# A change to a kernel

A Trainium2 kernel in raw Bass. Each change is traced through the code before it is run; then its result is given, and at the end why.

## The inputs

From the reference program:

~~~python
kernel_name = 'mk_dlrm_tower_d1_rec_r8_f150d3'
~~~

The reference program's inputs, by name, type and shape:

~~~text
dense_ctx: float32 [512, 16]
ids: int32 [512, 39]
tbl_0: float32 [12500, 16]
tbl_1: float32 [125000, 16]
tbl_2: float32 [1250, 16]
tbl_3: float32 [1000, 16]
tbl_4: float32 [1250, 16]
tbl_5: float32 [1000, 16]
tbl_6: float32 [12500, 16]
tbl_7: float32 [1250, 16]
tbl_8: float32 [1250, 16]
tbl_9: float32 [125000, 16]
tbl_10: float32 [1250, 16]
tbl_11: float32 [1000, 16]
tbl_12: float32 [125000, 16]
tbl_13: float32 [12500, 16]
tbl_14: float32 [125000, 16]
tbl_15: float32 [1250, 16]
tbl_16: float32 [125000, 16]
tbl_17: float32 [125000, 16]
tbl_18: float32 [1000, 16]
tbl_19: float32 [1000, 16]
tbl_20: float32 [125000, 16]
tbl_21: float32 [1000, 16]
tbl_22: float32 [1250, 16]
tbl_23: float32 [1250, 16]
tbl_24: float32 [125000, 16]
tbl_25: float32 [125000, 16]
tbl_26: float32 [1250, 16]
tbl_27: float32 [125000, 16]
tbl_28: float32 [1250, 16]
tbl_29: float32 [125000, 16]
tbl_30: float32 [1250, 16]
tbl_31: float32 [12500, 16]
tbl_32: float32 [12500, 16]
tbl_33: float32 [1250, 16]
tbl_34: float32 [1000, 16]
tbl_35: float32 [125000, 16]
tbl_36: float32 [1250, 16]
tbl_37: float32 [1250, 16]
tbl_38: float32 [12500, 16]
W_top1: float32 [272, 512]
b_top1: float32 [512]
W_top2: float32 [512, 256]
b_top2: float32 [256]
W_top3: float32 [256, 1]
L0_rec_W0: float32 [1521, 128]
L0_rec_W1: float32 [2496, 128]
L0_rec_W2: float32 [2496, 128]
L0_rec_b0: float32 [128]
L0_rec_b1: float32 [128]
L0_rec_b2: float32 [128]
~~~

## The kernel

This version passes the check below.

~~~python
from contextlib import ExitStack
import numpy as np
import concourse.bass as bass
from concourse import mybir
F32 = mybir.dt.float32
I32 = mybir.dt.int32
ALU = mybir.AluOpType
ACT = mybir.ActivationFunctionType
AX = mybir.AxisListType
B, F, D = 512, 39, 16
S = 128
G = S // 2
CB = 32
N = CB * D
CH = B // CB
FG = 128 // CB
NG = -(-F // FG)
LAST = (F - (NG - 1) * FG) * CB
WRAP_G = 5
XROWS = F + WRAP_G * FG
R = F // 2 + 1
P0 = 3 * F
T0 = -(-R // 3)
K0_LAST = (R - 3 * (T0 - 1)) * F
T1 = -(-F // 2)
K1_LAST = (F - 2 * (T1 - 1)) * G
T1_LO = T1 // 2
GT = 4
RING = 3
H1, H2 = 512, 256
ZD = 2 * S
DC = 16
TILES = [T0, T1, T1]
KLAST = [K0_LAST, K1_LAST, K1_LAST]
GROUPS = [-(-t // GT) for t in TILES]
PER_CHUNK = sum(GROUPS)
def first_group(layer, c):
    lead = GROUPS[0] + GROUPS[1] + GROUPS[0]
    if layer == 1:
        return c * PER_CHUNK + GROUPS[0]
    if layer == 2:
        if isinstance(c, int) and c == CH - 1:
            return CH * PER_CHUNK - GROUPS[2]
        return c * PER_CHUNK + lead
    if isinstance(c, int) and c == 0:
        return 0
    return c * PER_CHUNK + lead - PER_CHUNK - GROUPS[0]
def run_steps(eng, step):
    step(0, 0, 0)
    step(1, 0, 0)
    step(0, 1, 1)
    with eng.Fori(0, CH - 2, 2) as c0:
        for u in range(2):
            step(2, c0 + u, u)
            step(1, c0 + (u + 1), (u + 1) % 2)
            step(0, c0 + (u + 2), u)
    step(2, CH - 2, 0)
    step(1, CH - 1, 1)
    step(2, CH - 1, 1)
def group_slot(layer, par, gi):
    base = first_group(layer, par + 2)
    return (base + gi) % RING
assert PER_CHUNK % RING == 0 and CH % 2 == 0
def build(nc, tables, ids, offs, dense, w0a, w0b, w1, w2, wt1, wt2, cols, out):
    with ExitStack() as ctx:
        def sb(name, shape, dt=F32):
            return ctx.enter_context(nc.sbuf_tensor(name, shape, dt))
        def psum(name, shape):
            return ctx.enter_context(nc.psum_tensor(name, shape, F32))
        def sem(name):
            return ctx.enter_context(nc.semaphore(name))
        xt = nc.dram_tensor("xt_scratch", (CH, XROWS, N), F32, kind="Internal").ap()
        ids_sb = sb("ids_sb", [128, CH * NG], I32)
        offs_sb = sb("offs_sb", [128, NG], I32)
        idx_sb = sb("idx_sb", [128, 2, NG], I32)
        gath = sb("gath", [128, 2, NG, D])
        w0_sb = sb("w0_sb", [128, T0, S])
        w0b_sb = sb("w0b_sb", [128, T0, S])
        w1_sb = sb("w1_sb", [128, T1, S])
        w2_sb = sb("w2_sb", [128, T1, S])
        w_sb = [w0_sb, w1_sb, w2_sb]
        cols_sb = sb("cols_sb", [128, 3 + H1 // 128 + 2 * (H2 // 128)])
        bias = cols_sb[:, 0:3]
        bt1_sb = cols_sb[:, 3:3 + H1 // 128]
        bt2_sb = cols_sb[:, 3 + H1 // 128:3 + (H1 + H2) // 128]
        wt3_sb = cols_sb[:, 3 + (H1 + H2) // 128:3 + (H1 + 2 * H2) // 128]
        base = sb("base", [128, 2, N])
        rot = sb("rot", [128, 2, T0, N])
        xrep = sb("xrep", [128, 2, T1, N])
        z = sb("z", [128, RING, GT, N])
        h = sb("h", [128, 2, N])
        direct = sb("direct", [128, 3, N])
        zt = sb("zt", [128, 4, B])
        wt1_sb = sb("wt1_sb", [128, 4, H1])
        wt2_sb = sb("wt2_sb", [128, H1 // 128, H2])
        m1 = z[:, 0, 0:H1 // 128, :]
        m2 = z[:, 1, 0:H2 // 128, :]
        y_sb = sb("y_sb", [1, B])
        acc = [psum(f"acc{i}", [128, N]) for i in range(3)]
        pm = [psum(f"pm{i}", [128, B]) for i in range(H1 // 128)]
        s_ids = sem("s_ids")
        s_idx = sem("s_idx")
        s_w0 = sem("s_w0")
        s_w0zero = sem("s_w0zero")
        s_w0fold = sem("s_w0fold")
        s_w = [None, sem("s_w1"), sem("s_w2")]
        s_cols = sem("s_cols")
        s_wt = sem("s_wt")
        s_gathered = [sem(f"s_gathered{i}") for i in range(2)]
        s_stored = [sem(f"s_stored{i}") for i in range(2)]
        s_rot = [sem(f"s_rot{i}") for i in range(2)]
        s_xlo = [sem(f"s_xlo{i}") for i in range(2)]
        s_xhi = [sem(f"s_xhi{i}") for i in range(2)]
        s_zready = sem("s_zready")
        s_zused = sem("s_zused")
        s_hready = [None, sem("s_hready1"), sem("s_hready2")]
        s_evac = [sem(f"s_evac{i}") for i in range(3)]
        s_summed = [sem(f"s_summed{i}") for i in range(3)]
        s_m1 = sem("s_m1")
        s_m1r = sem("s_m1r")
        s_m2 = sem("s_m2")
        s_m2r = sem("s_m2r")
        s_y = sem("s_y")
        s_yc = sem("s_yc")
        s_out = sem("s_out")
        block = ctx.enter_context(nc.Block())
        @block.gpsimd
        def _(pool):
            pool.wait_ge(s_ids, 32)
            nc.gpsimd.memset(w0b_sb[0:64, 0, :], 0.0).then_inc(s_w0zero, 1)
            def gather(c, slot):
                nc.gpsimd.tensor_tensor(idx_sb[:, slot, :], ids_sb[:, bass.ds(c * NG, NG)], offs_sb[:, :],
                                        ALU.add).then_inc(s_idx, 1)
                pool.wait_ge(s_idx, c + 1)
                pool.nop(nofuse=True)
                for j in range(NG):
                    p = 128 if j < NG - 1 else LAST
                    nc.gpsimd.indirect_dma_start(
                        gath[0:p, slot, j, :], None, tables,
                        bass.IndirectOffsetOnAxis(ap=idx_sb[0:p, slot, j:j + 1], axis=0),
                    ).then_inc(s_gathered[slot], 16)
            gather(0, 0)
            gather(1, 1)
            with pool.Fori(1, CH // 2) as i:
                for u in range(2):
                    pool.wait_ge(s_stored[u], i * 48)
                    gather(i * 2 + u, u)
        @block.sync
        def _(sp):
            sp.dma_start(ids_sb[:, :], ids).then_inc(s_ids, 16)
            sp.dma_start(offs_sb[:, :], offs).then_inc(s_ids, 16)
            def store(c, slot, n):
                sp.wait_ge(s_gathered[slot], n * (16 * NG))
                g = gath[:, slot, :, :]
                m = (NG - 1) * FG
                sp.dma_start(xt[c, 0:m, :].rearrange("(j q) (b d) -> (q b) j d", q=FG, d=D),
                             g[:, 0:NG - 1, :]).then_inc(s_stored[slot], 16)
                sp.dma_start(xt[c, m:F, :].rearrange("q (b d) -> (q b) d", d=D),
                             g[0:LAST, NG - 1, :]).then_inc(s_stored[slot], 16)
                sp.dma_start(xt[c, F:XROWS, :].rearrange("(j q) (b d) -> (q b) j d", q=FG, d=D),
                             g[:, 0:WRAP_G, :]).then_inc(s_stored[slot], 16)
            def fields(c, first, dims):
                return bass.AP(tensor=xt.tensor, offset=c * (XROWS * N) + first * N,
                               ap=[[n * N, count] for n, count in dims] + [[1, N]])
            def load_rot(c, slot):
                for j in range(3):
                    nt = (R - j + 2) // 3
                    sp.dma_start(base[j * F:(j + 1) * F, slot, :], fields(c, 0, [[1, F]])).then_inc(s_rot[slot], 16)
                    sp.dma_start(rot[j * F:(j + 1) * F, slot, 0:nt, :],
                                 fields(c, j, [[1, F], [3, nt]])).then_inc(s_rot[slot], 16)
            def load_x(c, slot, lo):
                t0, t1 = (0, T1_LO) if lo else (T1_LO, T1)
                for half in range(2):
                    tn = t1 if half == 0 or t1 < T1 else (F // 2)
                    sp.dma_start(xrep[half * G:(half + 1) * G, slot, t0:tn, :],
                                 fields(c, 2 * t0 + half, [[0, G], [2, tn - t0]])
                                 ).then_inc((s_xlo if lo else s_xhi)[slot], 16)
            store(0, 0, 1)
            store(1, 1, 1)
            sp.dma_start(w0_sb[0:P0, 0:T0 - 1, :], w0a[0:P0 * (T0 - 1), :].rearrange("(t p) s -> p t s", p=P0)
                         ).then_inc(s_w0, 16)
            sp.dma_start(w0_sb[0:K0_LAST, T0 - 1, :], w0a[P0 * (T0 - 1):, :]).then_inc(s_w0, 16)
            sp.wait_ge(s_w0zero, 1)
            sp.dma_start(w0b_sb[F:P0, 0, :], w0b[0:2 * F, :]).then_inc(s_w0, 16)
            sp.dma_start(w0b_sb[0:P0, 1:T0 - 1, :],
                         w0b[2 * F:2 * F + P0 * (T0 - 2), :].rearrange("(t p) s -> p t s", p=P0)
                         ).then_inc(s_w0, 16)
            sp.dma_start(w0b_sb[0:K0_LAST, T0 - 1, :], w0b[2 * F + P0 * (T0 - 2):, :]).then_inc(s_w0, 16)
            for l, w in ((1, w1), (2, w2)):
                full = (T1 - 1) * 128
                sp.dma_start(w_sb[l][:, 0:T1 - 1, :], w[0:full, :].rearrange("(t p) s -> p t s", p=128)
                             ).then_inc(s_w[l], 16)
                sp.dma_start(w_sb[l][0:K1_LAST, T1 - 1, :], w[full:, :]).then_inc(s_w[l], 16)
                if l == 1:
                    sp.dma_start(cols_sb[:, :], cols).then_inc(s_cols, 16)
                    for u in range(2):
                        sp.wait_ge(s_stored[u], 48)
                        load_rot(u, u)
                        load_x(u, u, True)
                        load_x(u, u, False)
            sp.dma_start(wt1_sb[G:128, 0, :], wt1[0:G, :]).then_inc(s_wt, 16)
            sp.dma_start(wt1_sb[G:128, 1, :], wt1[G:2 * G, :]).then_inc(s_wt, 16)
            sp.dma_start(wt1_sb[:, 2, :], wt1[2 * G:ZD, :]).then_inc(s_wt, 16)
            sp.dma_start(wt1_sb[0:DC, 3, :], wt1[ZD:ZD + DC, :]).then_inc(s_wt, 16)
            sp.dma_start(zt[0:DC, 3, :], dense).then_inc(s_wt, 16)
            sp.dma_start(wt2_sb[:, :, :], wt2.rearrange("(k p) n -> p k n", p=128)).then_inc(s_wt, 16)
            with sp.Fori(1, CH // 2) as i:
                for u in range(2):
                    c = i * 2 + u
                    store(c, u, i + 1)
                    sp.wait_ge(s_stored[u], i * 48 + 48)
                    sp.wait_ge(s_zready, first_group(1, c - 2))
                    load_rot(c, u)
                    sp.wait_ge(s_zready, first_group(2, c - 2) + (T1_LO - 1) // GT + 1)
                    load_x(c, u, True)
                    sp.wait_ge(s_zready, first_group(2, c - 2) + GROUPS[2])
                    load_x(c, u, False)
            sp.wait_ge(s_yc, 1)
            sp.dma_start(out.rearrange("b o -> o b"), y_sb[:, :]).then_inc(s_out, 16)
            sp.wait_ge(s_out, 16)
        @block.vector
        def _(dve):
            dve.wait_ge(s_w0zero, 1)
            dve.wait_ge(s_w0, 80)
            nc.vector.tensor_tensor(w0_sb[0:P0, 0:T0 - 1, :], w0_sb[0:P0, 0:T0 - 1, :],
                                    w0b_sb[0:P0, 0:T0 - 1, :], ALU.add).then_inc(s_w0fold, 1)
            nc.vector.tensor_tensor(w0_sb[0:K0_LAST, T0 - 1, :], w0_sb[0:K0_LAST, T0 - 1, :],
                                    w0b_sb[0:K0_LAST, T0 - 1, :], ALU.add).then_inc(s_w0fold, 1)
            def sum_over_d(layer, c, n):
                p0 = 0 if layer == 2 else G
                dve.wait_ge(s_evac[layer], n)
                nc.vector.tensor_reduce(
                    zt[p0:128, layer, bass.ds(c * CB, CB)],
                    direct[p0:128, layer, :].rearrange("p (b d) -> p b d", d=D),
                    AX.X, ALU.add).then_inc(s_summed[layer], 1)
            def step(layer, c, par):
                first = first_group(layer, c)
                for gi in range(GROUPS[layer]):
                    n = first + gi
                    if not isinstance(n, int) or n >= RING:
                        dve.wait_ge(s_zused, n - (RING - 1))
                    if gi == 0:
                        if layer == 0:
                            dve.wait_ge(s_rot[par], rot_count(c, par))
                        else:
                            dve.wait_ge(s_hready[layer], c + 1)
                            if layer == 1:
                                dve.wait_ge(s_xlo[par], x_count(c, par))
                    if gi == T1_LO // GT and layer == 1:
                        dve.wait_ge(s_xhi[par], x_count(c, par))
                    slot = group_slot(layer, par, gi) if not isinstance(n, int) else n % RING
                    last = min(GT, TILES[layer] - gi * GT)
                    for k in range(last):
                        t = gi * GT + k
                        p = (P0 if layer == 0 else 128) if t < TILES[layer] - 1 else KLAST[layer]
                        if layer == 0:
                            a, b = rot[0:p, par, t, :], base[0:p, par, :]
                        else:
                            a, b = xrep[0:p, par, t, :], h[0:p, layer - 1, :]
                        ins = nc.vector.tensor_tensor(z[0:p, slot, k, :], a, b, ALU.mult)
                    ins.then_inc(s_zready, 1)
                    if layer == 2 and gi == 1:
                        sum_over_d(1, c, c + 1)
                    if layer == 1 and gi == 1:
                        sum_over_d(0, c, c + 1)
                    if layer == 1 and gi == GROUPS[1] - 1 and not (isinstance(c, int) and c == 0):
                        sum_over_d(2, c - 1, c)
            def x_count(c, par):
                return (c - par) * 16 + 32
            def rot_count(c, par):
                return (c - par) * (8 * 6) + 16 * 6
            run_steps(dve, step)
            sum_over_d(2, CH - 1, CH)
            dve.wait_ge(s_y, 1)
            nc.vector.tensor_copy(y_sb[:, :], acc[2][0:1, :]).then_inc(s_yc, 1)
        @block.tensor
        def _(pe):
            pe.wait_ge(s_w0fold, 2)
            def step(layer, c, par):
                first = first_group(layer, c)
                if isinstance(c, int) and c == 0 and layer > 0:
                    pe.wait_ge(s_w[layer], 32)
                if not (isinstance(c, int) and c == 0):
                    pe.wait_ge(s_evac[layer], c)
                for gi in range(GROUPS[layer]):
                    n = first + gi
                    pe.wait_ge(s_zready, n + 1)
                    if layer == 2 and gi == 0 and par == 0 and not isinstance(c, int):
                        pe.wait_ge(s_w[2], 32)
                    slot = group_slot(layer, par, gi) if not isinstance(n, int) else n % RING
                    for k in range(min(GT, TILES[layer] - gi * GT)):
                        t = gi * GT + k
                        p = (P0 if layer == 0 else 128) if t < TILES[layer] - 1 else KLAST[layer]
                        mm = nc.tensor.matmul(acc[layer][:, :], w_sb[layer][0:p, t, :], z[0:p, slot, k, :],
                                              start=(t == 0), stop=(t == TILES[layer] - 1))
                    mm.then_inc(s_zused, 1)
            run_steps(pe, step)
            pe.wait_ge(s_wt, 16 * 6)
            pe.wait_ge(s_cols, 16)
            pe.wait_ge(s_summed[0], CH)
            pe.wait_ge(s_summed[1], CH)
            for m in range(H1 // 128):
                ms = slice(m * 128, (m + 1) * 128)
                nc.tensor.matmul(pm[m][:, :], wt1_sb[0:DC, 3, ms], zt[0:DC, 3, :], start=True, stop=False)
                for k in range(2):
                    nc.tensor.matmul(pm[m][:, :], wt1_sb[G:128, k, ms], zt[G:128, k, :], start=False, stop=False)
            pe.wait_ge(s_summed[2], CH)
            for m in range(H1 // 128):
                nc.tensor.matmul(pm[m][:, :], wt1_sb[:, 2, m * 128:(m + 1) * 128], zt[:, 2, :],
                                 start=False, stop=True).then_inc(s_m1, 1)
            for k in range(H1 // 128):
                pe.wait_ge(s_m1r, k + 1)
                for m in range(H2 // 128):
                    mm = nc.tensor.matmul(acc[m][:, :], wt2_sb[:, k, m * 128:(m + 1) * 128], m1[:, k, :],
                                          start=(k == 0), stop=(k == H1 // 128 - 1))
                    if k == H1 // 128 - 1:
                        mm.then_inc(s_m2, 1)
            pe.wait_ge(s_evac[2], CH)
            for k in range(H2 // 128):
                pe.wait_ge(s_m2r, k + 1)
                mm = nc.tensor.matmul(acc[2][0:1, :], wt3_sb[:, k:k + 1], m2[:, k, :],
                                      start=(k == 0), stop=(k == H2 // 128 - 1))
            mm.then_inc(s_y, 1)
        @block.scalar
        def _(act):
            act.wait_ge(s_cols, 16)
            def step(layer, c, par):
                first = first_group(layer, c)
                act.wait_ge(s_zused, first + GROUPS[layer])
                if layer < 2:
                    nc.scalar.activation(h[0:G, layer, :], acc[layer][0:G, :], ACT.Relu,
                                         bias=bias[0:G, layer:layer + 1])
                    nc.scalar.activation(h[G:128, layer, :], acc[layer][0:G, :], ACT.Relu,
                                         bias=bias[0:G, layer:layer + 1]).then_inc(s_hready[layer + 1], 1)
                if not (isinstance(c, int) and c == 0):
                    act.wait_ge(s_summed[layer], c)
                p0 = 0 if layer == 2 else G
                nc.scalar.activation(direct[p0:128, layer, :], acc[layer][p0:128, :], ACT.Relu,
                                     bias=bias[p0:128, layer:layer + 1]).then_inc(s_evac[layer], 1)
            run_steps(act, step)
            for m in range(H1 // 128):
                act.wait_ge(s_m1, m + 1)
                nc.scalar.activation(m1[:, m, :], pm[m][:, :], ACT.Relu, bias=bt1_sb[:, m:m + 1]).then_inc(s_m1r, 1)
            for m in range(H2 // 128):
                act.wait_ge(s_m2, m + 1)
                nc.scalar.activation(m2[:, m, :], acc[m][:, :], ACT.Relu, bias=bt2_sb[:, m:m + 1]).then_inc(s_m2r, 1)
def kernel(**inputs):
    import concourse.bacc as bacc
    from concourse.bass_utils import run_bass_kernel_spmd
    tables = [np.asarray(inputs[f"tbl_{f}"]) for f in range(F)]
    starts = np.cumsum([0] + [t.shape[0] for t in tables[:-1]]).astype(np.int32)
    ids = np.zeros((NG * FG, B), np.int32)
    ids[0:F] = np.asarray(inputs["ids"]).T
    offs = np.zeros((NG * FG, B), np.int32)
    offs[0:F] = starts[:, None]
    def spread(a):
        return np.ascontiguousarray(a.reshape(NG, FG, CH, CB).transpose(1, 3, 2, 0).reshape(128, CH * NG))
    g = np.arange(F)
    w0 = np.asarray(inputs["L0_rec_W0"]).reshape(F, F, S)
    w0a = np.concatenate([w0[g, (g + r) % F] for r in range(R)])
    w0b = np.concatenate([w0[(g + r) % F, g] for r in range(1, R)])
    arrays = {
        "tables": np.concatenate(tables), "ids": spread(ids), "offs": spread(offs)[:, 0:NG].copy(),
        "dense": np.ascontiguousarray(np.asarray(inputs["dense_ctx"]).T),
        "w0a": w0a, "w0b": w0b,
        "w1": np.asarray(inputs["L0_rec_W1"]), "w2": np.asarray(inputs["L0_rec_W2"]),
        "wt1": np.asarray(inputs["W_top1"]), "wt2": np.asarray(inputs["W_top2"]),
        "cols": np.ascontiguousarray(np.concatenate(
            [np.asarray(inputs[n]).reshape(-1, 128) for n in
             ("L0_rec_b0", "L0_rec_b1", "L0_rec_b2", "b_top1", "b_top2", "W_top3")]).T),
    }
    nc = bacc.Bacc("TRN2", target_bir_lowering=False, num_devices=1)
    args = [nc.dram_tensor(n, a.shape, mybir.dt.from_np(a.dtype), kind="ExternalInput").ap() for n, a in arrays.items()]
    out = nc.dram_tensor("out", (B, 1), F32, kind="ExternalOutput").ap()
    build(nc, *args, out)
    return run_bass_kernel_spmd(nc, [arrays], core_ids=[0]).results[0]["out"]
~~~

## The check

Each version is built for the chip and then run in the instruction-level simulator with its race detector on. The run must end, and the outputs must be finite and agree with the reference within bounds. A version can fail by a data race, a semaphore race, a deadlock, NaN or inf, wrong values, a read of memory that it has not written, or a refusal by the build. The simulator fills memory that was never written with NaN and refuses most reads of bytes that still belong to an earlier tile. The race detector takes semaphore waits and drains, with what follows from them, as order. Queue order serves between TensorE's matmuls and transposes, except in the row-tile case below; on another engine it does not order a compute instruction's write after an earlier compute instruction's read, whatever the distance. It also counts as data races, when nothing orders them, two engines on one PSUM bank and 32-partition quadrant, reads included; two matmuls from different row tiles of one tiling mode into one bank and quadrant; and two Pool instructions in which different Q7 cores both read or both write the same 16 partitions, the cores being counted from each operand's start partition. A wait on an engine's compute instruction covers its earlier compute instructions. Most reads of SBUF or PSUM bytes last written under another tensor's name are refused, padding included.

## Change 1, to the kernel above

~~~diff
--- before.py
+++ after.py
@@ -3,6 +3,7 @@
 import concourse.bass as bass
 from concourse import mybir
 F32 = mybir.dt.float32
+F32R = mybir.dt.float32r
 I32 = mybir.dt.int32
 ALU = mybir.AluOpType
 ACT = mybir.ActivationFunctionType
@@ -24,27 +25,45 @@
 K0_LAST = (R - 3 * (T0 - 1)) * F
 T1 = -(-F // 2)
 K1_LAST = (F - 2 * (T1 - 1)) * G
-T1_LO = T1 // 2
-GT = 4
-RING = 3
+TH = T1 // 2
 H1, H2 = 512, 256
 ZD = 2 * S
 DC = 16
 TILES = [T0, T1, T1]
 KLAST = [K0_LAST, K1_LAST, K1_LAST]
-GROUPS = [-(-t // GT) for t in TILES]
-PER_CHUNK = sum(GROUPS)
-def first_group(layer, c):
-    lead = GROUPS[0] + GROUPS[1] + GROUPS[0]
+PLAN = [
+    [("S", 0, 3), ("N", 3, 4)],
+    [("S", 0, 3), ("N", 3, 4), ("S", 7, 3), ("N", 10, 4), ("S", 14, 3), ("N", 17, 3)],
+    [("N", 19, 1), ("N", 17, 2), ("S", 10, 3), ("N", 13, 4), ("S", 0, 3), ("N", 3, 4), ("N", 7, 3)],
+]
+PE_ORDER = [[1, 0], [1, 0, 3, 2, 5, 4], [0, 1, 3, 2, 5, 6, 4]]
+HALF_DONE = [None, 3, 4]
+NMAX, SMAX = 4, 3
+RING = {"N": 3, "S": 3}
+PER_LAYER = {k: [sum(g[0] == k for g in p) for p in PLAN] for k in "NS"}
+PER_CHUNK = {k: sum(v) for k, v in PER_LAYER.items()}
+S_TILES = SMAX * PER_CHUNK["S"]
+assert all(PER_CHUNK[k] % RING[k] == 0 for k in "NS") and CH % 2 == 0
+assert all(sorted(t for _, a, n in p for t in range(a, a + n)) == list(range(TILES[l])) for l, p in enumerate(PLAN))
+W_LOADS = sum(1 + (t + n == T1 and n > 1) for p in PLAN[1:] for _, t, n in p)
+def first_group(kind, layer, c):
+    n0, n1, n2 = PER_LAYER[kind]
+    each = PER_CHUNK[kind]
     if layer == 1:
-        return c * PER_CHUNK + GROUPS[0]
+        return c * each + n0
     if layer == 2:
-        if isinstance(c, int) and c == CH - 1:
-            return CH * PER_CHUNK - GROUPS[2]
-        return c * PER_CHUNK + lead
-    if isinstance(c, int) and c == 0:
-        return 0
-    return c * PER_CHUNK + lead - PER_CHUNK - GROUPS[0]
+        return CH * each - n2 if isinstance(c, int) and c == CH - 1 else c * each + 2 * n0 + n1
+    return 0 if isinstance(c, int) and c == 0 else c * each - n2
+def group_number(layer, c, i):
+    kind = PLAN[layer][i][0]
+    at = sum(g[0] == kind for g in PLAN[layer][:i])
+    number = first_group(kind, layer, c) + at
+    slot = (number if isinstance(number, int) else first_group(kind, layer, 2) + at) % RING[kind]
+    return number, slot
+def s_weight(layer, i):
+    return SMAX * (sum(PER_LAYER["S"][:layer]) + sum(g[0] == "S" for g in PLAN[layer][:i]))
+def n_weight(layer, i):
+    return sum(g[2] for g in PLAN[layer][:i] if g[0] == "N")
 def run_steps(eng, step):
     step(0, 0, 0)
     step(1, 0, 0)
@@ -57,10 +76,8 @@
     step(2, CH - 2, 0)
     step(1, CH - 1, 1)
     step(2, CH - 1, 1)
-def group_slot(layer, par, gi):
-    base = first_group(layer, par + 2)
-    return (base + gi) % RING
-assert PER_CHUNK % RING == 0 and CH % 2 == 0
+def is_chunk(c, k):
+    return isinstance(c, int) and c == k
 def build(nc, tables, ids, offs, dense, w0a, w0b, w1, w2, wt1, wt2, cols, out):
     with ExitStack() as ctx:
         def sb(name, shape, dt=F32):
@@ -74,45 +91,56 @@
         offs_sb = sb("offs_sb", [128, NG], I32)
         idx_sb = sb("idx_sb", [128, 2, NG], I32)
         gath = sb("gath", [128, 2, NG, D])
-        w0_sb = sb("w0_sb", [128, T0, S])
-        w0b_sb = sb("w0b_sb", [128, T0, S])
-        w1_sb = sb("w1_sb", [128, T1, S])
-        w2_sb = sb("w2_sb", [128, T1, S])
-        w_sb = [w0_sb, w1_sb, w2_sb]
+        wn_sb = [sb(f"wn{l}", [128, sum(g[2] for g in PLAN[l] if g[0] == "N"), S]) for l in range(3)]
+        wh_sb = sb("wh_sb", [128, S_TILES, S], F32R)
+        wl_sb = sb("wl_sb", [128, S_TILES, S], F32R)
         cols_sb = sb("cols_sb", [128, 3 + H1 // 128 + 2 * (H2 // 128)])
         bias = cols_sb[:, 0:3]
         bt1_sb = cols_sb[:, 3:3 + H1 // 128]
         bt2_sb = cols_sb[:, 3 + H1 // 128:3 + (H1 + H2) // 128]
         wt3_sb = cols_sb[:, 3 + (H1 + H2) // 128:3 + (H1 + 2 * H2) // 128]
-        base = sb("base", [128, 2, N])
-        rot = sb("rot", [128, 2, T0, N])
-        xrep = sb("xrep", [128, 2, T1, N])
-        z = sb("z", [128, RING, GT, N])
-        h = sb("h", [128, 2, N])
+        base = sb("base", [128, N])
+        rot = sb("rot", [128, T0, N])
+        xlo = sb("xlo", [128, 2, TH, N])
+        xhi = sb("xhi", [128, T1 - TH, N])
+        zn = sb("zn", [128, RING["N"], NMAX, N])
+        zs = sb("zs", [128, RING["S"], SMAX, N])
+        zh = sb("zh", [128, RING["S"], SMAX, N], F32R)
+        zl = sb("zl", [128, RING["S"], SMAX, N], F32R)
         direct = sb("direct", [128, 3, N])
         zt = sb("zt", [128, 4, B])
-        wt1_sb = sb("wt1_sb", [128, 4, H1])
-        wt2_sb = sb("wt2_sb", [128, H1 // 128, H2])
-        m1 = z[:, 0, 0:H1 // 128, :]
-        m2 = z[:, 1, 0:H2 // 128, :]
         y_sb = sb("y_sb", [1, B])
+        w0a_sb = zn[:, 0, :, :].rearrange("p a (b s) -> p (a b) s", s=S)
+        w0b_sb = zn[:, 1, :, :].rearrange("p a (b s) -> p (a b) s", s=S)
+        wst = zs[:, 0:2, :, :].rearrange("p r a (b s) -> p (r a b) s", s=S)
+        m1 = zn[:, 0, 0:H1 // 128, :]
+        m2 = zn[:, 1, 0:H2 // 128, :]
+        wt1_sb = rot[:, 0:4, :]
+        wt2_sb = rot[:, 4:6, :].rearrange("p a (b n) -> p (a b) n", n=H2)
         acc = [psum(f"acc{i}", [128, N]) for i in range(3)]
-        pm = [psum(f"pm{i}", [128, B]) for i in range(H1 // 128)]
+        h_ps = [psum(f"h{i}", [128, N]) for i in range(2)]
+        base_ps = psum("base_ps", [128, N])
+        pm = [psum(f"pm{i}", [128, B]) for i in range(2)] + h_ps
         s_ids = sem("s_ids")
         s_idx = sem("s_idx")
         s_w0 = sem("s_w0")
         s_w0zero = sem("s_w0zero")
-        s_w0fold = sem("s_w0fold")
-        s_w = [None, sem("s_w1"), sem("s_w2")]
+        s_fold = sem("s_fold")
+        s_w = sem("s_w")
+        s_wh = sem("s_wh")
+        s_wl = sem("s_wl")
         s_cols = sem("s_cols")
         s_wt = sem("s_wt")
         s_gathered = [sem(f"s_gathered{i}") for i in range(2)]
         s_stored = [sem(f"s_stored{i}") for i in range(2)]
-        s_rot = [sem(f"s_rot{i}") for i in range(2)]
+        s_rot = sem("s_rot")
+        s_base = sem("s_base")
         s_xlo = [sem(f"s_xlo{i}") for i in range(2)]
-        s_xhi = [sem(f"s_xhi{i}") for i in range(2)]
-        s_zready = sem("s_zready")
-        s_zused = sem("s_zused")
+        s_xhi = sem("s_xhi")
+        s_ready = {"N": sem("s_nready"), "S": sem("s_sready")}
+        s_used = {"N": sem("s_nused"), "S": sem("s_sused")}
+        s_hi = sem("s_hi")
+        s_lo = sem("s_lo")
         s_hready = [None, sem("s_hready1"), sem("s_hready2")]
         s_evac = [sem(f"s_evac{i}") for i in range(3)]
         s_summed = [sem(f"s_summed{i}") for i in range(3)]
@@ -123,28 +151,69 @@
         s_y = sem("s_y")
         s_yc = sem("s_yc")
         s_out = sem("s_out")
+        def done(eng, layer, c, groups):
+            kind = PLAN[layer][groups - 1][0]
+            k = sum(g[0] == kind for g in PLAN[layer][:groups])
+            eng.wait_ge(s_ready[kind], first_group(kind, layer, c) + k)
         block = ctx.enter_context(nc.Block())
         @block.gpsimd
         def _(pool):
+            nc.gpsimd.memset(w0b_sb[0:64, 0, :], 0.0).then_inc(s_w0zero, 1)
             pool.wait_ge(s_ids, 32)
-            nc.gpsimd.memset(w0b_sb[0:64, 0, :], 0.0).then_inc(s_w0zero, 1)
-            def gather(c, slot):
+            def index(c, slot):
                 nc.gpsimd.tensor_tensor(idx_sb[:, slot, :], ids_sb[:, bass.ds(c * NG, NG)], offs_sb[:, :],
                                         ALU.add).then_inc(s_idx, 1)
-                pool.wait_ge(s_idx, c + 1)
-                pool.nop(nofuse=True)
-                for j in range(NG):
+            def gather(slot, js):
+                for j in js:
                     p = 128 if j < NG - 1 else LAST
                     nc.gpsimd.indirect_dma_start(
                         gath[0:p, slot, j, :], None, tables,
                         bass.IndirectOffsetOnAxis(ap=idx_sb[0:p, slot, j:j + 1], axis=0),
                     ).then_inc(s_gathered[slot], 16)
-            gather(0, 0)
-            gather(1, 1)
-            with pool.Fori(1, CH // 2) as i:
+            def indexed(c):
+                pool.wait_ge(s_idx, c + 1)
+                pool.nop(nofuse=True)
+            def low(layer, c, i):
+                number, slot = group_number(layer, c, i)
+                tiles = PLAN[layer][i][2]
+                p = P0 if layer == 0 else 128
+                pool.wait_ge(s_hi, number + 1)
+                nc.gpsimd.tensor_tensor(zl[0:p, slot, 0:tiles, :], zs[0:p, slot, 0:tiles, :],
+                                        zh[0:p, slot, 0:tiles, :].bitcast(F32), ALU.subtract).then_inc(s_lo, 1)
+            def lows(layer, c):
+                for i, g in enumerate(PLAN[layer]):
+                    if g[0] == "S":
+                        low(layer, c, i)
+            def body(c, slot, stored):
+                work = [(l, d, i) for l, d in ((2, 0), (1, 1), (0, 2)) for i, g in enumerate(PLAN[l]) if g[0] == "S"]
+                per = -(-NG // (len(work) - 1))
+                for k, (l, d, i) in enumerate(work):
+                    low(l, c + d, i)
+                    if stored is not None:
+                        if k == 0:
+                            pool.wait_ge(s_stored[slot], stored)
+                            index(c + 3, slot)
+                            indexed(c + 3)
+                        gather(slot, range(k * per, min(NG, k * per + per)))
+            for c in range(2):
+                index(c, c)
+                indexed(c)
+                gather(c, range(NG))
+            pool.wait_ge(s_stored[0], 48)
+            index(2, 0)
+            indexed(2)
+            gather(0, range(NG))
+            lows(0, 0)
+            lows(1, 0)
+            lows(0, 1)
+            with pool.Fori(0, (CH - 4) // 2) as i:
                 for u in range(2):
-                    pool.wait_ge(s_stored[u], i * 48)
-                    gather(i * 2 + u, u)
+                    body(i * 2 + u, 1 - u, i * 48 + 48 * (u + 1))
+            body(CH - 4, 1, 48 * ((CH - 4) // 2 + 1))
+            body(CH - 3, 0, None)
+            lows(2, CH - 2)
+            lows(1, CH - 1)
+            lows(2, CH - 1)
         @block.sync
         def _(sp):
             sp.dma_start(ids_sb[:, :], ids).then_inc(s_ids, 16)
@@ -162,59 +231,51 @@
             def fields(c, first, dims):
                 return bass.AP(tensor=xt.tensor, offset=c * (XROWS * N) + first * N,
                                ap=[[n * N, count] for n, count in dims] + [[1, N]])
-            def load_rot(c, slot):
+            def load_rot(c):
                 for j in range(3):
                     nt = (R - j + 2) // 3
-                    sp.dma_start(base[j * F:(j + 1) * F, slot, :], fields(c, 0, [[1, F]])).then_inc(s_rot[slot], 16)
-                    sp.dma_start(rot[j * F:(j + 1) * F, slot, 0:nt, :],
-                                 fields(c, j, [[1, F], [3, nt]])).then_inc(s_rot[slot], 16)
-            def load_x(c, slot, lo):
-                t0, t1 = (0, T1_LO) if lo else (T1_LO, T1)
+                    sp.dma_start(base[j * F:(j + 1) * F, :], fields(c, 0, [[1, F]])).then_inc(s_rot, 16)
+                    sp.dma_start(rot[j * F:(j + 1) * F, 0:nt, :],
+                                 fields(c, j, [[1, F], [3, nt]])).then_inc(s_rot, 16)
+            def load_x(c, dst, t0, t1, s):
                 for half in range(2):
-                    tn = t1 if half == 0 or t1 < T1 else (F // 2)
-                    sp.dma_start(xrep[half * G:(half + 1) * G, slot, t0:tn, :],
-                                 fields(c, 2 * t0 + half, [[0, G], [2, tn - t0]])
-                                 ).then_inc((s_xlo if lo else s_xhi)[slot], 16)
+                    tn = t1 if half == 0 or t1 < T1 else F // 2
+                    sp.dma_start(dst[half * G:(half + 1) * G, 0:tn - t0, :],
+                                 fields(c, 2 * t0 + half, [[0, G], [2, tn - t0]])).then_inc(s, 16)
+            def load_lo(c, slot):
+                load_x(c, xlo[:, slot, :, :], 0, TH, s_xlo[slot])
+            def load_hi(c):
+                load_x(c, xhi[:, :, :], TH, T1, s_xhi)
             store(0, 0, 1)
+            sp.wait_ge(s_stored[0], 48)
+            load_rot(0)
+            load_lo(0, 0)
+            load_hi(0)
             store(1, 1, 1)
-            sp.dma_start(w0_sb[0:P0, 0:T0 - 1, :], w0a[0:P0 * (T0 - 1), :].rearrange("(t p) s -> p t s", p=P0)
-                         ).then_inc(s_w0, 16)
-            sp.dma_start(w0_sb[0:K0_LAST, T0 - 1, :], w0a[P0 * (T0 - 1):, :]).then_inc(s_w0, 16)
-            sp.wait_ge(s_w0zero, 1)
-            sp.dma_start(w0b_sb[F:P0, 0, :], w0b[0:2 * F, :]).then_inc(s_w0, 16)
-            sp.dma_start(w0b_sb[0:P0, 1:T0 - 1, :],
-                         w0b[2 * F:2 * F + P0 * (T0 - 2), :].rearrange("(t p) s -> p t s", p=P0)
-                         ).then_inc(s_w0, 16)
-            sp.dma_start(w0b_sb[0:K0_LAST, T0 - 1, :], w0b[2 * F + P0 * (T0 - 2):, :]).then_inc(s_w0, 16)
-            for l, w in ((1, w1), (2, w2)):
-                full = (T1 - 1) * 128
-                sp.dma_start(w_sb[l][:, 0:T1 - 1, :], w[0:full, :].rearrange("(t p) s -> p t s", p=128)
-                             ).then_inc(s_w[l], 16)
-                sp.dma_start(w_sb[l][0:K1_LAST, T1 - 1, :], w[full:, :]).then_inc(s_w[l], 16)
-                if l == 1:
-                    sp.dma_start(cols_sb[:, :], cols).then_inc(s_cols, 16)
-                    for u in range(2):
-                        sp.wait_ge(s_stored[u], 48)
-                        load_rot(u, u)
-                        load_x(u, u, True)
-                        load_x(u, u, False)
+            sp.wait_ge(s_stored[1], 48)
+            done(sp, 0, 0, len(PLAN[0]))
+            load_rot(1)
+            load_lo(1, 1)
+            with sp.Fori(1, CH // 2) as i:
+                for u in range(2):
+                    c = i * 2 + u
+                    store(c, u, i + 1)
+                    sp.wait_ge(s_stored[u], i * 48 + 48)
+                    done(sp, 0, c - 1, len(PLAN[0]))
+                    load_rot(c)
+                    done(sp, 2, c - 2, HALF_DONE[2])
+                    load_hi(c - 1)
+                    done(sp, 2, c - 2, len(PLAN[2]))
+                    load_lo(c, u)
+            done(sp, 2, CH - 2, HALF_DONE[2])
+            load_hi(CH - 1)
+            done(sp, 0, CH - 1, len(PLAN[0]))
             sp.dma_start(wt1_sb[G:128, 0, :], wt1[0:G, :]).then_inc(s_wt, 16)
             sp.dma_start(wt1_sb[G:128, 1, :], wt1[G:2 * G, :]).then_inc(s_wt, 16)
             sp.dma_start(wt1_sb[:, 2, :], wt1[2 * G:ZD, :]).then_inc(s_wt, 16)
             sp.dma_start(wt1_sb[0:DC, 3, :], wt1[ZD:ZD + DC, :]).then_inc(s_wt, 16)
             sp.dma_start(zt[0:DC, 3, :], dense).then_inc(s_wt, 16)
-            sp.dma_start(wt2_sb[:, :, :], wt2.rearrange("(k p) n -> p k n", p=128)).then_inc(s_wt, 16)
-            with sp.Fori(1, CH // 2) as i:
-                for u in range(2):
-                    c = i * 2 + u
-                    store(c, u, i + 1)
-                    sp.wait_ge(s_stored[u], i * 48 + 48)
-                    sp.wait_ge(s_zready, first_group(1, c - 2))
-                    load_rot(c, u)
-                    sp.wait_ge(s_zready, first_group(2, c - 2) + (T1_LO - 1) // GT + 1)
-                    load_x(c, u, True)
-                    sp.wait_ge(s_zready, first_group(2, c - 2) + GROUPS[2])
-                    load_x(c, u, False)
+            sp.dma_start(wt2_sb, wt2.rearrange("(k p) n -> p k n", p=128)).then_inc(s_wt, 16)
             sp.wait_ge(s_yc, 1)
             sp.dma_start(out.rearrange("b o -> o b"), y_sb[:, :]).then_inc(s_out, 16)
             sp.wait_ge(s_out, 16)
@@ -222,10 +283,21 @@
         def _(dve):
             dve.wait_ge(s_w0zero, 1)
             dve.wait_ge(s_w0, 80)
-            nc.vector.tensor_tensor(w0_sb[0:P0, 0:T0 - 1, :], w0_sb[0:P0, 0:T0 - 1, :],
-                                    w0b_sb[0:P0, 0:T0 - 1, :], ALU.add).then_inc(s_w0fold, 1)
-            nc.vector.tensor_tensor(w0_sb[0:K0_LAST, T0 - 1, :], w0_sb[0:K0_LAST, T0 - 1, :],
-                                    w0b_sb[0:K0_LAST, T0 - 1, :], ALU.add).then_inc(s_w0fold, 1)
+            for i, (kind, t0, n) in enumerate(PLAN[0]):
+                dst, at = (wn_sb[0], n_weight(0, i)) if kind == "N" else (wst, s_weight(0, i))
+                whole = n - (t0 + n == T0)
+                nc.vector.tensor_tensor(dst[0:P0, at:at + whole, :], w0a_sb[0:P0, t0:t0 + whole, :],
+                                        w0b_sb[0:P0, t0:t0 + whole, :], ALU.add).then_inc(s_fold, 1)
+                if t0 + n == T0:
+                    nc.vector.tensor_tensor(dst[0:K0_LAST, at + whole, :], w0a_sb[0:K0_LAST, T0 - 1, :],
+                                            w0b_sb[0:K0_LAST, T0 - 1, :], ALU.add).then_inc(s_fold, 1)
+            for l in range(3):
+                a, b = SMAX * sum(PER_LAYER["S"][:l]), SMAX * sum(PER_LAYER["S"][:l + 1])
+                p = P0 if l == 0 else 128
+                dve.wait_ge(s_wh, l + 1)
+                nc.vector.tensor_tensor(wl_sb[0:p, a:b, :], wst[0:p, a:b, :], wh_sb[0:p, a:b, :].bitcast(F32),
+                                        ALU.subtract).then_inc(s_wl, 1)
+            dve.wait_ge(s_wl, 3)
             def sum_over_d(layer, c, n):
                 p0 = 0 if layer == 2 else G
                 dve.wait_ge(s_evac[layer], n)
@@ -233,67 +305,80 @@
                     zt[p0:128, layer, bass.ds(c * CB, CB)],
                     direct[p0:128, layer, :].rearrange("p (b d) -> p b d", d=D),
                     AX.X, ALU.add).then_inc(s_summed[layer], 1)
+            def x_tiles(layer, par, p, t, n):
+                if layer == 0:
+                    return rot[0:p, t:t + n, :]
+                return xlo[0:p, par, t:t + n, :] if t < TH else xhi[0:p, t - TH:t - TH + n, :]
             def step(layer, c, par):
-                first = first_group(layer, c)
-                for gi in range(GROUPS[layer]):
-                    n = first + gi
-                    if not isinstance(n, int) or n >= RING:
-                        dve.wait_ge(s_zused, n - (RING - 1))
-                    if gi == 0:
-                        if layer == 0:
-                            dve.wait_ge(s_rot[par], rot_count(c, par))
-                        else:
-                            dve.wait_ge(s_hready[layer], c + 1)
-                            if layer == 1:
-                                dve.wait_ge(s_xlo[par], x_count(c, par))
-                    if gi == T1_LO // GT and layer == 1:
-                        dve.wait_ge(s_xhi[par], x_count(c, par))
-                    slot = group_slot(layer, par, gi) if not isinstance(n, int) else n % RING
-                    last = min(GT, TILES[layer] - gi * GT)
-                    for k in range(last):
-                        t = gi * GT + k
-                        p = (P0 if layer == 0 else 128) if t < TILES[layer] - 1 else KLAST[layer]
-                        if layer == 0:
-                            a, b = rot[0:p, par, t, :], base[0:p, par, :]
-                        else:
-                            a, b = xrep[0:p, par, t, :], h[0:p, layer - 1, :]
-                        ins = nc.vector.tensor_tensor(z[0:p, slot, k, :], a, b, ALU.mult)
-                    ins.then_inc(s_zready, 1)
-                    if layer == 2 and gi == 1:
+                for i, (kind, t0, n) in enumerate(PLAN[layer]):
+                    number, slot = group_number(layer, c, i)
+                    if not isinstance(number, int) or number >= RING[kind]:
+                        dve.wait_ge(s_used["N"] if kind == "N" else s_lo, number - (RING[kind] - 1))
+                    if i == 0 and layer == 0:
+                        dve.wait_ge(s_rot, c * 96 + 96)
+                        dve.wait_ge(s_base, c + 1)
+                    if i == 0 and layer > 0:
+                        dve.wait_ge(s_hready[layer], c + 1)
+                    if i == 0 and layer == 1:
+                        dve.wait_ge(s_xlo[par], (c - par) * 16 + 32)
+                    if i == HALF_DONE[1] and layer == 1:
+                        dve.wait_ge(s_xhi, c * 32 + 32)
+                    other = base_ps if layer == 0 else h_ps[layer - 1]
+                    p = P0 if layer == 0 else 128
+                    z = zn if kind == "N" else zs
+                    ragged = t0 + n == TILES[layer]
+                    if n > ragged:
+                        m = n - ragged
+                        ins = nc.vector.tensor_tensor(z[0:p, slot, 0:m, :], x_tiles(layer, par, p, t0, m),
+                                                      other[0:p, :].unsqueeze(1).broadcast_to([p, m, N]), ALU.mult)
+                    if ragged:
+                        k = KLAST[layer]
+                        ins = nc.vector.tensor_tensor(z[0:k, slot, n - 1, :], x_tiles(layer, par, k, t0 + n - 1, 1)[:, 0, :],
+                                                      other[0:k, :], ALU.mult)
+                    ins.then_inc(s_ready[kind], 1)
+                    if layer == 2 and i == 2:
                         sum_over_d(1, c, c + 1)
-                    if layer == 1 and gi == 1:
+                    if layer == 1 and i == 2:
                         sum_over_d(0, c, c + 1)
-                    if layer == 1 and gi == GROUPS[1] - 1 and not (isinstance(c, int) and c == 0):
-                        sum_over_d(2, c - 1, c)
-            def x_count(c, par):
-                return (c - par) * 16 + 32
-            def rot_count(c, par):
-                return (c - par) * (8 * 6) + 16 * 6
+                if layer == 0 and not isinstance(c, int):
+                    sum_over_d(2, c - 2, c - 1)
+                if layer == 2 and is_chunk(c, CH - 1):
+                    sum_over_d(2, c - 1, c)
             run_steps(dve, step)
             sum_over_d(2, CH - 1, CH)
             dve.wait_ge(s_y, 1)
             nc.vector.tensor_copy(y_sb[:, :], acc[2][0:1, :]).then_inc(s_yc, 1)
         @block.tensor
         def _(pe):
-            pe.wait_ge(s_w0fold, 2)
+            pe.wait_ge(s_fold, 1 + len(PLAN[0]))
+            pe.wait_ge(s_wl, 3)
             def step(layer, c, par):
-                first = first_group(layer, c)
-                if isinstance(c, int) and c == 0 and layer > 0:
-                    pe.wait_ge(s_w[layer], 32)
-                if not (isinstance(c, int) and c == 0):
+                if is_chunk(c, 0) and layer == 1:
+                    pe.wait_ge(s_w, W_LOADS * 16)
+                if layer < 2 and not is_chunk(c, 0):
                     pe.wait_ge(s_evac[layer], c)
-                for gi in range(GROUPS[layer]):
-                    n = first + gi
-                    pe.wait_ge(s_zready, n + 1)
-                    if layer == 2 and gi == 0 and par == 0 and not isinstance(c, int):
-                        pe.wait_ge(s_w[2], 32)
-                    slot = group_slot(layer, par, gi) if not isinstance(n, int) else n % RING
-                    for k in range(min(GT, TILES[layer] - gi * GT)):
-                        t = gi * GT + k
+                if layer == 0 and not isinstance(c, int):
+                    pe.wait_ge(s_evac[2], c - 1)
+                if layer == 2 and is_chunk(c, CH - 1):
+                    pe.wait_ge(s_evac[2], c)
+                out_ps = acc[layer][:, :]
+                for o, i in enumerate(PE_ORDER[layer]):
+                    kind, t0, n = PLAN[layer][i]
+                    number, slot = group_number(layer, c, i)
+                    pe.wait_ge(s_ready["N"] if kind == "N" else s_lo, number + 1)
+                    for k in range(n):
+                        t = t0 + k
                         p = (P0 if layer == 0 else 128) if t < TILES[layer] - 1 else KLAST[layer]
-                        mm = nc.tensor.matmul(acc[layer][:, :], w_sb[layer][0:p, t, :], z[0:p, slot, k, :],
-                                              start=(t == 0), stop=(t == TILES[layer] - 1))
-                    mm.then_inc(s_zused, 1)
+                        first, last = o == 0 and k == 0, o == len(PLAN[layer]) - 1 and k == n - 1
+                        if kind == "N":
+                            mm = nc.tensor.matmul(out_ps, wn_sb[layer][0:p, n_weight(layer, i) + k, :],
+                                                  zn[0:p, slot, k, :], start=first, stop=last)
+                        else:
+                            a = s_weight(layer, i) + k
+                            nc.tensor.matmul(out_ps, wl_sb[0:p, a, :], zh[0:p, slot, k, :], start=first, stop=False)
+                            nc.tensor.matmul(out_ps, wh_sb[0:p, a, :], zl[0:p, slot, k, :], start=False, stop=False)
+                            mm = nc.tensor.matmul(out_ps, wh_sb[0:p, a, :], zh[0:p, slot, k, :], start=False, stop=last)
+                    mm.then_inc(s_used[kind], 1)
             run_steps(pe, step)
             pe.wait_ge(s_wt, 16 * 6)
             pe.wait_ge(s_cols, 16)
@@ -323,20 +408,94 @@
             mm.then_inc(s_y, 1)
         @block.scalar
         def _(act):
+            act.dma_start(w0a_sb[0:P0, 0:T0 - 1, :], w0a[0:P0 * (T0 - 1), :].rearrange("(t p) s -> p t s", p=P0)
+                          ).then_inc(s_w0, 16)
+            act.dma_start(w0a_sb[0:K0_LAST, T0 - 1, :], w0a[P0 * (T0 - 1):, :]).then_inc(s_w0, 16)
+            act.wait_ge(s_w0zero, 1)
+            act.dma_start(w0b_sb[F:P0, 0, :], w0b[0:2 * F, :]).then_inc(s_w0, 16)
+            act.dma_start(w0b_sb[0:P0, 1:T0 - 1, :],
+                          w0b[2 * F:2 * F + P0 * (T0 - 2), :].rearrange("(t p) s -> p t s", p=P0)
+                          ).then_inc(s_w0, 16)
+            act.dma_start(w0b_sb[0:K0_LAST, T0 - 1, :], w0b[2 * F + P0 * (T0 - 2):, :]).then_inc(s_w0, 16)
+            for l, w in ((1, w1), (2, w2)):
+                for i, (kind, t0, n) in enumerate(PLAN[l]):
+                    dst, at = (wn_sb[l], n_weight(l, i)) if kind == "N" else (wst, s_weight(l, i))
+                    whole = n - (t0 + n == T1)
+                    if whole:
+                        act.dma_start(dst[:, at:at + whole, :],
+                                      w[t0 * 128:(t0 + whole) * 128, :].rearrange("(t p) s -> p t s", p=128)
+                                      ).then_inc(s_w, 16)
+                    if whole < n:
+                        act.dma_start(dst[0:K1_LAST, at + whole, :], w[(T1 - 1) * 128:, :]).then_inc(s_w, 16)
+            act.dma_start(cols_sb[:, :], cols).then_inc(s_cols, 16)
+            for l in range(3):
+                a, b = SMAX * sum(PER_LAYER["S"][:l]), SMAX * sum(PER_LAYER["S"][:l + 1])
+                p = P0 if l == 0 else 128
+                if l == 0:
+                    act.wait_ge(s_fold, 1)
+                else:
+                    act.wait_ge(s_w, W_LOADS * 16)
+                nc.scalar.copy(wh_sb[0:p, a:b, :], wst[0:p, a:b, :]).then_inc(s_wh, 1)
             act.wait_ge(s_cols, 16)
-            def step(layer, c, par):
-                first = first_group(layer, c)
-                act.wait_ge(s_zused, first + GROUPS[layer])
+            def high(layer, c, groups):
+                p = P0 if layer == 0 else 128
+                for i in groups:
+                    if PLAN[layer][i][0] == "S":
+                        number, slot = group_number(layer, c, i)
+                        n = PLAN[layer][i][2]
+                        act.wait_ge(s_ready["S"], number + 1)
+                        if not isinstance(number, int) or number >= RING["S"]:
+                            act.wait_ge(s_used["S"], number - (RING["S"] - 1))
+                        nc.scalar.copy(zh[0:p, slot, 0:n, :], zs[0:p, slot, 0:n, :]).then_inc(s_hi, 1)
+            def copy_base(c):
+                act.wait_ge(s_rot, c * 96 + 96)
+                if not is_chunk(c, 0):
+                    done(act, 0, c - 1, len(PLAN[0]))
+                nc.scalar.copy(base_ps[0:P0, :], base[0:P0, :]).then_inc(s_base, 1)
+            def finish(layer, c):
+                for kind in "NS":
+                    act.wait_ge(s_used[kind], first_group(kind, layer, c) + PER_LAYER[kind][layer])
                 if layer < 2:
-                    nc.scalar.activation(h[0:G, layer, :], acc[layer][0:G, :], ACT.Relu,
+                    nc.scalar.activation(h_ps[layer][0:G, :], acc[layer][0:G, :], ACT.Relu,
                                          bias=bias[0:G, layer:layer + 1])
-                    nc.scalar.activation(h[G:128, layer, :], acc[layer][0:G, :], ACT.Relu,
+                    nc.scalar.activation(h_ps[layer][G:128, :], acc[layer][0:G, :], ACT.Relu,
                                          bias=bias[0:G, layer:layer + 1]).then_inc(s_hready[layer + 1], 1)
-                if not (isinstance(c, int) and c == 0):
-                    act.wait_ge(s_summed[layer], c)
+                    if not is_chunk(c, 0):
+                        act.wait_ge(s_summed[layer], c)
+                elif is_chunk(c, CH - 1):
+                    act.wait_ge(s_summed[2], c)
                 p0 = 0 if layer == 2 else G
                 nc.scalar.activation(direct[p0:128, layer, :], acc[layer][p0:128, :], ACT.Relu,
                                      bias=bias[p0:128, layer:layer + 1]).then_inc(s_evac[layer], 1)
+            def step(layer, c, par):
+                s_at = [i for i, g in enumerate(PLAN[layer]) if g[0] == "S"]
+                if layer == 0:
+                    if isinstance(c, int):
+                        copy_base(c)
+                    high(0, c, s_at)
+                    if not is_chunk(c, 0):
+                        finish(1, c - 1)
+                        if not isinstance(c, int):
+                            act.wait_ge(s_summed[2], c - 1)
+                elif layer == 1:
+                    if is_chunk(c, 0):
+                        finish(0, c)
+                        high(1, c, s_at)
+                    else:
+                        high(1, c, s_at[:1])
+                        finish(2, c - 1)
+                        if not is_chunk(c, CH - 1):
+                            copy_base(c + 1)
+                        high(1, c, s_at[1:])
+                else:
+                    if is_chunk(c, CH - 1):
+                        finish(1, c)
+                        high(2, c, s_at)
+                        finish(2, c)
+                    else:
+                        high(2, c, s_at[:1])
+                        finish(0, c + 1)
+                        high(2, c, s_at[1:])
             run_steps(act, step)
             for m in range(H1 // 128):
                 act.wait_ge(s_m1, m + 1)
~~~

### Trace

1. The diff, hunk by hunk.
   - Constants: `PLAN`, `PE_ORDER`, two rings of 3 (N, S), new group numbering.
   - Buffers: `wn`, `wh_sb`/`wl_sb` and `zh`/`zl` in F32R, single `base`/`rot`/`xhi`, double `xlo`. Views: `w0a_sb`, `w0b_sb`, `m1`, `m2` on `zn`; `wst` on `zs`; `wt1_sb`, `wt2_sb` on `rot`.
   - PSUM: `h_ps`, `base_ps`, `pm` partly on `h_ps`.
   - Semaphores: `s_fold`, `s_w`, `s_wh`, `s_wl`, `s_base`, `s_ready`, `s_used`, `s_hi`, `s_lo`.
   - Pool: earlier memset, `low`, interleaved gathers.
   - SP: new load order, tower weights last.
   - DVE: fold, weight split, multi-tile products. PE: three F32R products per S tile.
   - ACT: weight DMAs, `high`, `copy_base`, moved `finish`.

2. Space, bytes per partition: ids, offs, idx, gath 2040; `wn` 29 tiles 14848; `wh`+`wl` 18432; cols 44; base 2048; rot 14336; xlo 40960; xhi 20480; zn 24576; zs, zh, zl 55296; direct 6144; zt 8192; y 2048. The sum is 209444. The Trainium skill gives about 208 KiB usable, so about 3,400 remain. PSUM: 3 + 2 + 1 + 2 = 8 banks, exactly all.

3. Group numbers. `PER_LAYER` is N [1,3,5], S [1,3,2], so 9 and 6 per chunk. For N: (0,0)=0, (1,0)=1, (0,1)=9-5=4, (2,0)=2+3=5, (1,1)=10, (0,2)=13, (2,1)=14; each is the running total. At the end (2,14)=126+5=131, (1,15)=136, (2,15)=144-5=139. Both totals are multiples of 3, so slots from chunk 2 hold for loop chunks. `PE_ORDER` keeps each kind's own order (layer 2: N 0,1,3,5,6 and S 2,4), so `s_used` counts match.

4. Weight staging. `wst` is 2*3*4 = 24 tiles and 18 are used. `W_LOADS`: layer 1 gives 6+1; layer 2 gives 7, since the (19,1) group has only its ragged load. 14 DMAs are issued. Fold increments are 1, 2, 3 and PE waits 1+2.
   Can the first product overwrite staging bytes still being read? `dve.wait_ge(s_wl, 3)` covers the folds and DVE's `wst` reads; the three `s_wh` waits cover ACT's reads. The `w0b_sb` memset precedes its DMAs by `act.wait_ge(s_w0zero, 1)`, and rows 0 to 38 of tile 0 keep zero.

5. The S ring. DVE writes `zs`, ACT rounds to `zh`, Pool writes `zl`, PE reads both.
   - `zs` reuse waits `s_lo` >= number-2, which follows both readers.
   - `zh` reuse waits `s_used["S"]` >= number-2; PE had waited `s_lo`, so Pool's read of `zh` is over too.
   - `zl` reuse has no PE wait of its own, but `pool.wait_ge(s_hi, number + 1)` follows ACT's `s_used` wait.
   Pool's order is (0,0), (1,0), (0,1), then 2c, 1(c+1), 0(c+2), the order of ACT's `high` calls. All Pool tensor operands start at partition 0, so the cores stay on their own partitions.

6. Gathers. Body c gathers chunk c+3. Six S groups give per=2, so k=0..4 issue all ten. At i=0: u=0 gathers chunk 3 in slot 1 after 48 (chunk 1 stored); u=1 gathers chunk 4 in slot 0 after 96 (chunk 2 stored). Body 12 gathers 15 after 48*7, chunk 13's store. `index` follows the stored wait, so old offsets are free.

7. Loads. `load_rot(c)` waits for layer 0's N group of c-1. DVE's `s_base` wait precedes that group, so ACT's read of `base` is finished. `rot` has 7, 7, 6 tiles by j; tile 6 is read on 78 partitions only. `load_hi(c-1)` waits for four layer-2 groups of c-2, exactly tiles 10 to 19; the remaining groups use `xlo`, released by the seventh. Tile 19 is loaded and read on 64 partitions. `s_rot` grows by 96, `s_xhi` by 32, and the next load cannot start before the previous waits pass.

8. PSUM banks.
   - `h_ps[0]`: `finish(0,c+1)` waits for PE use of (0,c+1), which DVE made after step(1,c), so its reads are over. `h_ps[1]`: `finish(1,c)` likewise follows step(2,c-1).
   - `base_ps`: `done(act, 0, c - 1, ...)` waits on the second, last layer-0 group.
   - `acc[2]`: for c=2 PE waits `s_evac[2]` >= 1 in step(0,2), before step(2,1). The loop ends at >= 14 before step(2,14), and step(2,15) waits 15.
   - `pm[2]`, `pm[3]` are the `h_ps` banks. PE has by then waited for the last N groups and all `s_lo`, so DVE has finished.
   DVE products take one SBUF and one PSUM input, which the PSUM page of the Trainium skill allows. Pool touches no PSUM.

9. `direct[2]`. In `finish` only chunk 15 waits `s_summed[2]`. Is chunk 1's write loose? ACT's step(0,2) ends with `act.wait_ge(s_summed[2], c - 1)`, that is >= 1, before step(1,2) runs `finish(2,1)`. DVE gives it at the end of its step(0,2). Chunk 14 follows the >= 14 wait of step(0,15). DVE sums chunk 14 inside step(2,15), ahead of ACT's wait of 15.

10. Cycles. ACT step(1,c) runs `high` of the first S group, `finish(2,c-1)`, `copy_base(c+1)`, then the rest. `copy_base(c+1)` needs gather(c+1), which body c-2 ends after low(1,c-1,4), and `load_rot(c+1)` after DVE's step(0,c); both are older work.
   DVE's `sum_over_d(1,c)` in step(2,c) needs `finish(1,c)`, in ACT's step(0,c+1) earlier. `sum_over_d(0,c)` needs `finish(0,c)`, in ACT's step(2,c-1).
   PE takes layer 2's S4 last, yet DVE's N5 and N6 need only N0 and N1 used. In body c, Pool waits for chunk c+1's store; SP reaches it after layer 2 of c-2 is ready. No cycle appears. At the start Pool waits for store 0, which waits only for gather 0.

11. Tail and arithmetic. `rot` receives tower weights after `done(sp, 0, CH - 1, ...)`, DVE's last reads. `m1` and `m2` in `zn` follow `s_m1`/`s_m2`, behind all PE reads. The S products are wl*zh + wh*zl + wh*zh, dropping only low times low. `start` is on the first product of the PE order; `stop` closes the last wh*zh. Layer 2's opening K=64 product still covers all 128 output partitions. F32R operands come in pairs and are written as F32R; on whether the builder requires this the Trainium skill does not say.

12. Weighing. No fault was found. The riskiest new access is the `h_ps` write beside DVE reads, closed by `act.wait_ge(s_used[kind], ...)` in `finish`. The residual risks are the F32R operand rules and the narrow space. The forecast is a pass.

Verdict before the run: it passes the check (chance of passing: 83 in 100).

### Result

The version passed the check.

## Why change 1 passed

A near version failed with a data race:

~~~text
RaceCondition: Single-core race (core 0)
WRITE(zn) without proper synchronization with prior op WRITE(zn) which is Pool instruction #5, but this WRITE is only synchronized with Pool instructions through #4. The current op is SDMA packets on HWDGE queue of Activation (qActDynamicHW) engines 0,1,2,3,4,5,6,7,8,9,10,11,12 (#2 on engine 0).
Prior Instruction I-52 :  PL Memset out=[dt.float32@zn_set+2048:[[6144, 64], [1, 128]]] mode=Const constant=0  update:S[s_w0zero]++1
[cut]
~~~

From that version to this one:

~~~diff
--- before.py
+++ after.py
@@ -412,4 +412,5 @@
                           ).then_inc(s_w0, 16)
             act.dma_start(w0a_sb[0:K0_LAST, T0 - 1, :], w0a[P0 * (T0 - 1):, :]).then_inc(s_w0, 16)
+            act.wait_ge(s_w0zero, 1)
             act.dma_start(w0b_sb[F:P0, 0, :], w0b[0:2 * F, :]).then_inc(s_w0, 16)
             act.dma_start(w0b_sb[0:P0, 1:T0 - 1, :],
~~~

The change moves the `w0b` loads from the SP queue to the ACT queue and puts `w0b_sb` inside `zn`. Two writers share bytes, as they did before the change. Pool's `nc.gpsimd.memset(w0b_sb[0:64, 0, :], 0.0)` covers partitions 0 to 63 of tile 0, and ACT's `act.dma_start(w0b_sb[F:P0, 0, :], w0b[0:2 * F, :])` covers 39 to 116. They overlap on 39 to 63.

Only `act.wait_ge(s_w0zero, 1)` orders them. The near version differs by that one line, and its message names this pair: the prior op is a Pool `Memset` on `zn` that updates `s_w0zero`, and the current op is a DMA on `qActDynamicHW`. The offset of 2048 elements is slot 1 of `zn`, where `w0b_sb` lies. Engines 0 to 12 are 13 engines, and 13 is the largest count up to 16 that divides 78 partitions.

The passing kernel before the change had `sp.wait_ge(s_w0zero, 1)` ahead of the same DMA on SP. DVE's own wait on `s_w0zero` cannot replace it, since it holds only DVE.

The deciding rule, taken from the message, is that the later write must be synchronized with the Pool instruction that wrote before it. A memset landing last would zero loaded weights (not run).

The trace in hindsight. The forecast was right. Step 4 meets the place that the near run tests, quoting `act.wait_ge(s_w0zero, 1)` and stating that the memset precedes its DMAs. Step 12 ranks the `h_ps` write as riskiest instead; the near run shows only that the staging wait is needed.

The recount gives 209444 bytes with about 3,400 left, 8 PSUM banks, 14 weight DMAs against `W_LOADS`, 3 folds, and group numbers 131, 136 and 139. In step 10, N5 and N6 need only N0 and N1 used, as stated.

Step 11 left the builder's F32R rules open and step 12 added the narrow space; the pass settles both for the build and the simulator. Nothing here shows a chip run.

To carry over. When a load that overwrites part of a memset region moves to another engine's queue, check that the wait on the memset's semaphore moves to that queue and stands before the load; a wait on the later reader does not order the two writes.
